# A change to a kernel

A Trainium2 kernel in Tile. Each change is traced through the code before it is run; then its result is given, and at the end why.

## The inputs

The reference program's inputs, by name, type and shape:

~~~text
x: float32 [16, 1024, 256]
adj: int32 [1024, 1024]
L0_gnn_W: float32 [256, 256]
L0_gnn_a: float32 [128]
L1_gnn_W: float32 [256, 256]
L1_gnn_a: float32 [512, 1]
L2_gnn_W: float32 [256, 256]
L2_gnn_a: float32 [4, 128]
L3_gnn_W: float32 [256, 256]
L3_gnn_a: float32 [512, 1]
~~~

## The kernel

This version passes the check below.

~~~python
import math
from contextlib import ExitStack
import concourse.bass as bass
import concourse.tile as tile
from concourse import mybir
from concourse._compat import with_exitstack
from concourse.masks import make_identity
F32 = mybir.dt.float32
BF16 = mybir.dt.bfloat16
I32 = mybir.dt.int32
U8 = mybir.dt.uint8
AF = mybir.ActivationFunctionType
ALU = mybir.AluOpType
AX = mybir.AxisListType
PSUM = bass.MemoryType.PSUM
P = 128
EPS = 1e-5
SHIFT = 60.0
EXP_SHIFT = math.exp(SHIFT)
STREAMS = 4
WBUFS = 19
PREPARATION = (0, 0, 1, 2, 3, 3, 4, 4, 5, 5, 5, 5, 6, 6, 7, 7, 8, 9)
LAYERS = [
    (4, 0.2, 0, 0),
    (1, 0.2, 0, 0),
    (4, 0.2, 128, 1),
    (1, 0.01, 0, 1),
]
@with_exitstack
def kernel_body(ctx: ExitStack, tc: tile.TileContext, x, adj, ws, avs, out):
    nc = tc.nc
    B, N, F = x.shape
    C = N // P
    K = F // P
    HALF = C // 2
    const = ctx.enter_context(tc.tile_pool(name="const", bufs=1))
    ident = const.tile([P, P], F32, name="ident")
    make_identity(nc, ident)
    neghalf = const.tile([P, C], F32, name="neghalf")
    nc.gpsimd.memset(neghalf, -0.5)
    half1 = const.tile([P, 1], F32, name="half1")
    nc.gpsimd.memset(half1, 0.5)
    ones = const.tile([P, P], F32, name="ones")
    nc.gpsimd.memset(ones, 1.0)
    masks = [const.tile([P, C, N], U8, name=f"mask{i}") for i in range(2)]
    wx = []
    for l, (H, _, _, _) in enumerate(LAYERS):
        wx.append(const.tile([P, K, F + 2 * H], F32, name=f"wx{l}"))
    nbias = [const.tile([P, 1], F32, name=f"nbias{l}") for l in range(len(LAYERS))]
    rbias = [const.tile([P, 1], F32, name=f"rbias{l}") for l in range(len(LAYERS))]
    with tc.tile_pool(name="wprep", bufs=2) as wp, tc.tile_pool(
        name="wpsum", bufs=2, space=PSUM
    ) as wps:
        for l, (H, slope, hs, _) in enumerate(LAYERS):
            D = F // H
            nc.sync.dma_start(out=wx[l][:, :, 0:F], in_=ws[l].rearrange("(k p) f -> p k f", p=P))
            a_bc = wp.tile([P, 2, H, D], F32, name="a_bc")
            for part in range(2):
                nc.scalar.dma_start(
                    out=a_bc[:, part],
                    in_=bass.AP(tensor=avs[l].tensor, offset=avs[l].offset + part * D,
                                ap=[[0, P], [hs, H], [1, D]]),
                )
            for k in range(K):
                for part in range(2):
                    prod = wp.tile([P, H, D], F32, name="prod")
                    nc.vector.tensor_mul(
                        prod, wx[l][:, k, 0:F].rearrange("p (h d) -> p h d", h=H), a_bc[:, part])
                    nc.vector.tensor_reduce(
                        wx[l][:, k, F + part * H:F + (part + 1) * H], prod, AX.X, ALU.add)
            sq = wp.tile([P, K, H], F32, name="sq")
            wd = wx[l][:, :, F + H:F + 2 * H]
            nc.vector.tensor_tensor(sq, wd, wd, op=ALU.mult)
            pn = wps.tile([P, H], F32, name="pn")
            for k in range(K):
                nc.tensor.matmul(pn, lhsT=ones, rhs=sq[:, k, :], start=(k == 0),
                                 stop=(k == K - 1))
            bound = wp.tile([P, 1], F32, name="bound")
            nc.vector.tensor_reduce(bound, pn, AX.X, ALU.max)
            nc.gpsimd.tensor_tensor(bound, bound, half1, op=ALU.pow)
            nc.vector.tensor_scalar(nbias[l], bound, -16.01 * slope, None, op0=ALU.mult)
            nc.vector.tensor_scalar(rbias[l], bound, -16.01 * (1.0 - slope), SHIFT,
                                    op0=ALU.mult, op1=ALU.add)
    with tc.tile_pool(name="mprep", bufs=2) as mp, tc.tile_pool(
        name="mpsum", bufs=2, space=PSUM
    ) as mps:
        identb = mp.tile([P, P], BF16, name="identb", bufs=1)
        nc.vector.tensor_copy(identb, ident)
        for ic in range(C):
            a_raw = mp.tile([P, N], I32, name="a_raw")
            nc.sync.dma_start(out=a_raw, in_=adj[ic * P:(ic + 1) * P, :])
            sgn = mp.tile([P, N], BF16, name="sgn")
            nc.vector.tensor_scalar(sgn, a_raw, -1.0, 1.0, op0=ALU.max, op1=ALU.min)
            pm = mps.tile([P, C, P], BF16, name="pm")
            for jc in range(C):
                nc.tensor.transpose(pm[:, jc, :], sgn[:, jc * P:(jc + 1) * P], identb)
            for m, op in ((0, ALU.is_gt), (1, ALU.not_equal)):
                nc.vector.tensor_scalar(masks[m][:, :, ic * P:(ic + 1) * P], pm, 0.0, None, op0=op)
    xpool = ctx.enter_context(tc.tile_pool(name="xpool", bufs=STREAMS))
    prep = ctx.enter_context(tc.tile_pool(name="prep", bufs=2))
    small = ctx.enter_context(tc.tile_pool(name="small", bufs=4))
    work = ctx.enter_context(tc.tile_pool(name="work", bufs=2))
    ps_g = ctx.enter_context(tc.tile_pool(name="ps_g", bufs=2, space=PSUM))
    ps_acc = ctx.enter_context(tc.tile_pool(name="ps_acc", bufs=2, space=PSUM))
    dram = ctx.enter_context(tc.tile_pool(name="dram", bufs=4, space=bass.MemoryType.DRAM))
    ps_p = ctx.enter_context(tc.tile_pool(name="ps_p", bufs=2, space=PSUM))
    L = len(LAYERS)
    steps = order_of_steps(B, L)
    xs = {}
    state = [dict() for _ in steps]
    def load(b):
        xs[b] = xpool.tile([P, C, F], F32, name="x")
        nc.sync.dma_start(out=xs[b], in_=x[b].rearrange("(c p) f -> p c f", p=P))
    def preparation(n):
        b, l = steps[n]
        H, slope, _, _ = LAYERS[l]
        D = F // H
        st = state[n]
        def stats(half):
            if half == 0:
                st["mv"] = small.tile([P, C, 2], F32, name="mv")
                st["bn"] = small.tile([P, C, 6], F32, name="bn")
            for c in range(half * HALF, (half + 1) * HALF):
                nc.vector.bn_stats(st["bn"][:, c, :], xs[b][:, c, :])
                nc.vector.bn_aggr(st["mv"][:, c, :], st["bn"][:, c, :])
            if half == 1:
                rstd = st["rstd"] = small.tile([P, C], F32, name="rstd")
                nc.gpsimd.tensor_scalar(rstd, st["mv"][:, :, 1], EPS, None, op0=ALU.add)
                nc.gpsimd.tensor_tensor(rstd, rstd, neghalf, op=ALU.pow)
                shift = st["shift"] = small.tile([P, C], F32, name="shift")
                nc.gpsimd.tensor_tensor(shift, st["mv"][:, :, 0], rstd, op=ALU.mult)
                nc.gpsimd.tensor_scalar(shift, shift, -1.0, None, op0=ALU.mult)
        def normalise(half):
            xn = st["xn", half] = prep.tile([P, HALF, F], F32, name="t4", bufs=3)
            for q in range(HALF):
                c = half * HALF + q
                nc.scalar.activation(xn[:, q, :], xs[b][:, c, :], AF.Identity,
                                     bias=st["shift"][:, c:c + 1], scale=st["rstd"][:, c:c + 1])
        def transpose(half, k):
            if k == 0:
                st["hT", half] = prep.tile([P, K, HALF * P], F32, name="hT")
            pt = ps_p.tile([P, HALF, P], F32, name="pp")
            for q in range(HALF):
                nc.tensor.transpose(pt[:, q, :], st["xn", half][:, q, k * P:(k + 1) * P], ident)
            nc.scalar.activation(st["hT", half][:, k, :], pt.rearrange("p q i -> p (q i)"),
                                 AF.Relu)
        def project(c):
            if c == 0:
                st["whx"] = prep.tile([P, C, H, D + 1], F32, name="whx", bufs=3)
                st["sd"] = small.tile([P, C, 2 * H], F32, name="sd")
            whx = st["whx"]
            half, q = divmod(c, HALF)
            pw = ps_p.tile([P, F + 2 * H], F32, name="pp")
            for k in range(K):
                nc.tensor.matmul(pw, lhsT=st["hT", half][:, k, q * P:(q + 1) * P],
                                 rhs=wx[l][:, k, :], start=(k == 0), stop=(k == K - 1))
            nc.scalar.activation(whx[:, c, :, D], pw[:, F + H:F + 2 * H], AF.Exp, bias=nbias[l],
                                 scale=slope)
            nc.scalar.activation(st["sd"][:, c, :], pw[:, F:F + 2 * H], AF.Copy)
            if H == 1:
                nc.scalar.activation(whx[:, c, 0, 0:D], pw[:, 0:D], AF.Copy,
                                     scale=whx[:, c, 0, D:D + 1])
            else:
                nc.scalar.activation(whx[:, c, :, 0:D],
                                     pw[:, 0:F].rearrange("p (h d) -> p h d", h=H), AF.Copy)
                nc.gpsimd.tensor_tensor(whx[:, c, :, 0:D], whx[:, c, :, 0:D],
                                        whx[:, c, :, D:D + 1].to_broadcast([P, H, D]),
                                        op=ALU.mult)
        def factors():
            sd = st["sd"]
            rcol = st["rcol"] = small.tile([P, C, H], F32, name="rcol")
            nc.scalar.activation(rcol, sd[:, :, H:2 * H], AF.Exp, bias=rbias[l],
                                 scale=1.0 - slope)
            gcol = st["gcol"] = small.tile([P, C, H], F32, name="gcol")
            nc.scalar.activation(gcol, sd[:, :, 0:H], AF.Exp, bias=rbias[l],
                                 scale=-(1.0 - slope))
            nc.gpsimd.tensor_scalar(gcol, gcol, EXP_SHIFT, None, op0=ALU.min)
        def rows():
            pt = ps_p.tile([C * H, P], F32, name="pp")
            nc.tensor.transpose(pt, st["gcol"].rearrange("p c h -> p (c h)"), ident)
            gT = small.tile([C * H, P], F32, name="gT", bufs=2)
            nc.scalar.activation(gT, pt, AF.Copy)
            st["grow"] = dram.tile([H, C, P], F32, name="grow")
            nc.sync.dma_start(out=st["grow"].rearrange("h c i -> c h i"), in_=gT)
        out = [lambda: stats(0), lambda: stats(1), lambda: normalise(0), lambda: normalise(1)]
        for half in range(2):
            out += [lambda half=half, k=k: transpose(half, k) for k in range(K)]
            out += [lambda c=c: project(c) for c in range(half * HALF, (half + 1) * HALF)]
        return list(zip(PREPARATION, out + [factors, rows], strict=True))
    def fetch(n, h):
        gs = state[n]["gs", h] = work.tile([P, N], F32, name="gs", bufs=2)
        nc.sync.dma_start(out=gs, in_=state[n]["grow"][h].rearrange("c i -> (c i)")
                          .partition_broadcast(P))
    def broadcast(n, h):
        g = state[n]["g", h] = ps_g.tile([P, N], F32, name="g")
        nc.scalar.activation(g, state[n]["gs", h], AF.Copy)
    def weights(n, h, jc):
        w = state[n]["w", h, jc] = work.tile([P, N], F32, name="w", bufs=WBUFS)
        nc.vector.scalar_tensor_tensor(w, state[n]["g", h], state[n]["rcol"][:, jc, h:h + 1],
                                       masks[LAYERS[steps[n][1]][3]][:, jc, :],
                                       op0=ALU.max, op1=ALU.mult)
    def aggregate(n, h, i0, per):
        H = LAYERS[steps[n][1]][0]
        D = F // H
        st = state[n]
        if h == 0 and i0 == 0:
            st["y"] = work.tile([P, C, H, D + 1], F32, name="y")
        acc = ps_acc.tile([P, per, D + 1], F32, name="acc")
        cols = P // 2 if H > 1 else P
        for q in range(per):
            for jc in range(C):
                for o in range((i0 + q) * P, (i0 + q + 1) * P, cols):
                    nc.tensor.matmul(acc[o % P:o % P + cols, q, :],
                                     lhsT=st["w", h, jc][:, o:o + cols],
                                     rhs=st["whx"][:, jc, h, :], start=(jc == 0),
                                     stop=(jc == C - 1))
        nc.scalar.activation(st["y"][:, i0:i0 + per, h, :], acc, AF.Copy)
    def finish(n):
        b, l = steps[n]
        H = LAYERS[l][0]
        D = F // H
        st = state[n]
        def views(half):
            s = slice(half * HALF, (half + 1) * HALF)
            return (xs[b][:, s, :].rearrange("p c (h d) -> p (c h) d", h=H),
                    st["y"][:, s, :, 0:D].rearrange("p c h d -> p (c h) d"),
                    st["r"][:, s, :].rearrange("p c h -> p (c h)"))
        def divide():
            st["r"] = small.tile([P, C, H], F32, name="r")
            nc.vector.reciprocal(st["r"], st["y"][:, :, :, D])
        def scaled(half):
            xh, yh, r = views(half)
            nc.gpsimd.tensor_tensor(yh, yh, r[:, :, None].to_broadcast([P, HALF * H, D]),
                                    op=ALU.mult)
            if l < L - 1:
                e = st["e", half] = prep.tile([P, HALF * H, D], F32, name="t4", bufs=3)
                nc.gpsimd.tensor_scalar(e, yh, 0.0, -3.0e38, op0=ALU.min, op1=ALU.max)
        def exponential(half):
            if l < L - 1:
                nc.scalar.activation(st["e", half], st["e", half], AF.Exp)
        def add(half):
            xh, yh, r = views(half)
            if l < L - 1:
                e = st["e", half]
                nc.vector.scalar_tensor_tensor(e, e, -1.0, yh, op0=ALU.add, op1=ALU.max)
                nc.gpsimd.tensor_add(xh, xh, e)
                return
            nc.vector.scalar_tensor_tensor(xh, yh, 0.0, xh, op0=ALU.max, op1=ALU.add)
            nc.sync.dma_start(
                out=out[b, half * HALF * P:(half + 1) * HALF * P, :].rearrange(
                    "(c p) f -> p c f", p=P), in_=xs[b][:, half * HALF:(half + 1) * HALF, :])
            if half == 1 and b + STREAMS < B:
                load(b + STREAMS)
        return [(0, divide), (0, lambda: scaled(0)), (1, lambda: scaled(1)),
                (1, lambda: exponential(0)), (2, lambda: exponential(1)),
                (2, lambda: add(0)), (3, lambda: add(1))]
    def groups(n):
        if LAYERS[steps[n][1]][0] == 1:
            return [(0, i, 1) for i in range(C)]
        return [(h, i, HALF) for h in range(LAYERS[steps[n][1]][0]) for i in (0, HALF)]
    tiles = [(n, h, jc) for n, (b, l) in enumerate(steps) for h in range(LAYERS[l][0])
             for jc in range(C)]
    place = {t: i for i, t in enumerate(tiles)}
    done = {"tiles": 0, "g": 0, "gs": 0, "free": 0, "prepared": 0, "wanted": 0}
    agenda = []
    def prepare(upto):
        while agenda and (agenda[0][0] <= upto or agenda[0][1] < done["wanted"]):
            _, n, piece, last = agenda.pop(0)
            piece()
            if last:
                done["prepared"] = n + 1
                fetch_heads()
    def plan(n, at):
        new = preparation(n)
        agenda.extend((at + k, n, piece, i == len(new) - 1) for i, (k, piece) in enumerate(new))
        agenda.sort(key=lambda a: a[:2])
    def fetch_heads():
        while done["gs"] < min(done["g"] + 2 * C, len(tiles)):
            n, h, _ = tiles[done["gs"]]
            if n >= done["prepared"]:
                break
            fetch(n, h)
            done["gs"] += C
    def emit_tiles(upto, must=False):
        while done["tiles"] < min(upto, len(tiles)):
            i = done["tiles"]
            while done["g"] <= min(i + C // 2, len(tiles) - 1):
                n, h, _ = tiles[done["g"]]
                if n >= done["prepared"]:
                    if i < done["g"] or not must:
                        break
                    done["wanted"] = n + 1
                    prepare(-1)
                broadcast(n, h)
                done["g"] += C
                fetch_heads()
            if i >= done["g"]:
                return
            weights(*tiles[i])
            done["tiles"] += 1
    for b in range(STREAMS):
        load(b)
    ready_at = [-1] * len(steps)
    last = {}
    for n, (b, l) in enumerate(steps):
        ready_at[n] = last.get(b % STREAMS, -9)
        last[b % STREAMS] = n
    for n in range(2):
        plan(n, -99)
        prepare(0)
    ending = []
    with tc.manual_schedule():
        for n in range(len(steps)):
            for k, (h, i0, per) in enumerate(groups(n)):
                if n + 2 < len(steps) and k == (0 if ready_at[n + 2] < n - 1 else 4):
                    plan(n + 2, 8 * n + k)
                emit_tiles(place[n, h, C - 1] + 1, must=True)
                aggregate(n, h, i0, per)
                if i0 + per == C:
                    done["free"] = place[n, h, C - 1] + 1
                while ending and ending[0][0] <= k:
                    ending.pop(0)[1]()
                prepare(8 * n + k)
                ahead = 4 if per > 1 else 2
                emit_tiles(min(done["tiles"] + ahead, done["free"] + WBUFS))
            for _, piece in ending:
                piece()
            ending = finish(n)
        for _, piece in ending:
            piece()
def order_of_steps(B, L):
    depth = B // STREAMS * L
    one = [[(k // L * STREAMS + s, k % L) for k in range(depth)] for s in range(STREAMS)]
    at = [0] * STREAMS
    turns = [0, 1, 2, 0, 3, 2] + [0, 1, 2, 3] * depth
    steps = []
    for s in turns:
        if at[s] < depth:
            steps.append(one[s][at[s]])
            at[s] += 1
    return steps
_OUT = ((16, 1024, 256), "float32")
def kernel(**inputs):
    import numpy as np
    import concourse.bacc as bacc
    from concourse.bass_utils import run_bass_kernel_spmd
    nc = bacc.Bacc("TRN2", target_bir_lowering=False, num_devices=1)
    arrays, aps = {}, {}
    for name, a in inputs.items():
        a = np.ascontiguousarray(a)
        arrays[f"in_{name}"] = a
        aps[name] = nc.dram_tensor(f"in_{name}", a.shape, mybir.dt.from_np(a.dtype),
                                   kind="ExternalInput").ap()
    out = nc.dram_tensor("out_0", _OUT[0], mybir.dt.from_np(np.dtype(_OUT[1])),
                         kind="ExternalOutput").ap()
    with tile.TileContext(nc) as tc:
        kernel_body(tc, aps["x"], aps["adj"], [aps[f"L{l}_gnn_W"] for l in range(4)],
                         [aps[f"L{l}_gnn_a"] for l in range(4)], out)
    r = run_bass_kernel_spmd(nc, [arrays], core_ids=[0])
    return r.results[0]["out_0"]
~~~

## The check

Each version is built for the chip and then run in the instruction-level simulator with its race detector on. The run must end, and the outputs must be finite and agree with the reference within bounds. A version can fail by a data race, a semaphore race, a deadlock, NaN or inf, wrong values, a read of memory that it has not written, or a refusal by the build. The simulator fills memory that was never written with NaN and refuses most reads of bytes that still belong to an earlier tile. Tile gives a tile its slot at its first write; tiles of one tag take their slots in the order in which the code first writes them, while other ready work may be reordered; a deadlock over slots is found when the kernel is built.

## Change 1, to the kernel above

~~~diff
--- before.py
+++ after.py
@@ -18,8 +18,11 @@
 SHIFT = 60.0
 EXP_SHIFT = math.exp(SHIFT)
 STREAMS = 4
-WBUFS = 19
-PREPARATION = (0, 0, 1, 2, 3, 3, 4, 4, 5, 5, 5, 5, 6, 6, 7, 7, 8, 9)
+WBUFS = 17
+PREPARATION = {
+    1: (0, (0, 0, 2, 3, 4, 4, 5, 5, 6, 6, 6, 6, 7, 7, 8, 8, 9, 10, 10, 12)),
+    4: (-4, (0, 0, 2, 3, 4, 4, 7, 7, 7, 7, 7, 7, 9, 9, 9, 9, 10, 11, 11, 13)),
+}
 LAYERS = [
     (4, 0.2, 0, 0),
     (1, 0.2, 0, 0),
@@ -96,7 +99,7 @@
                 nc.tensor.transpose(pm[:, jc, :], sgn[:, jc * P:(jc + 1) * P], identb)
             for m, op in ((0, ALU.is_gt), (1, ALU.not_equal)):
                 nc.vector.tensor_scalar(masks[m][:, :, ic * P:(ic + 1) * P], pm, 0.0, None, op0=op)
-    xpool = ctx.enter_context(tc.tile_pool(name="xpool", bufs=STREAMS))
+    xpool = ctx.enter_context(tc.tile_pool(name="xpool", bufs=STREAMS + 1))
     prep = ctx.enter_context(tc.tile_pool(name="prep", bufs=2))
     small = ctx.enter_context(tc.tile_pool(name="small", bufs=4))
     work = ctx.enter_context(tc.tile_pool(name="work", bufs=2))
@@ -109,7 +112,6 @@
     xs = {}
     state = [dict() for _ in steps]
     def load(b):
-        xs[b] = xpool.tile([P, C, F], F32, name="x")
         nc.sync.dma_start(out=xs[b], in_=x[b].rearrange("(c p) f -> p c f", p=P))
     def preparation(n):
         b, l = steps[n]
@@ -131,7 +133,7 @@
                 nc.gpsimd.tensor_tensor(shift, st["mv"][:, :, 0], rstd, op=ALU.mult)
                 nc.gpsimd.tensor_scalar(shift, shift, -1.0, None, op0=ALU.mult)
         def normalise(half):
-            xn = st["xn", half] = prep.tile([P, HALF, F], F32, name="t4", bufs=3)
+            xn = st["xn", half] = prep.tile([P, HALF, F], F32, name="xn")
             for q in range(HALF):
                 c = half * HALF + q
                 nc.scalar.activation(xn[:, q, :], xs[b][:, c, :], AF.Identity,
@@ -186,19 +188,29 @@
         for half in range(2):
             out += [lambda half=half, k=k: transpose(half, k) for k in range(K)]
             out += [lambda c=c: project(c) for c in range(half * HALF, (half + 1) * HALF)]
-        return list(zip(PREPARATION, out + [factors, rows], strict=True))
+        return [(begin[n] + k, piece) for k, piece in
+                zip(PREPARATION[H][1], out + [factors, rows, lambda: fetch_heads(n + 1), lambda: None],
+                    strict=True)]
     def fetch(n, h):
-        gs = state[n]["gs", h] = work.tile([P, N], F32, name="gs", bufs=2)
+        gs = state[n]["gs", h] = work.tile([P, N], F32, name="gs", bufs=1)
         nc.sync.dma_start(out=gs, in_=state[n]["grow"][h].rearrange("c i -> (c i)")
                           .partition_broadcast(P))
     def broadcast(n, h):
         g = state[n]["g", h] = ps_g.tile([P, N], F32, name="g")
         nc.scalar.activation(g, state[n]["gs", h], AF.Copy)
-    def weights(n, h, jc):
-        w = state[n]["w", h, jc] = work.tile([P, N], F32, name="w", bufs=WBUFS)
-        nc.vector.scalar_tensor_tensor(w, state[n]["g", h], state[n]["rcol"][:, jc, h:h + 1],
-                                       masks[LAYERS[steps[n][1]][3]][:, jc, :],
-                                       op0=ALU.max, op1=ALU.mult)
+    def weights(n, h, t):
+        H, _, _, mask = LAYERS[steps[n][1]]
+        st = state[n]
+        w = work.tile([P, N], F32, name="w", bufs=WBUFS)
+        if H > 1:
+            parts = [(t, 0, N)]
+        else:
+            parts = [(t % HALF * 2 + i, t // HALF * (N // 2), N // 2) for i in range(2)]
+        for i, (jc, o, size) in enumerate(parts):
+            st["w", h, jc, o] = w[:, i * size:(i + 1) * size]
+            nc.vector.scalar_tensor_tensor(
+                st["w", h, jc, o], st["g", h][:, o:o + size], st["rcol"][:, jc, h:h + 1],
+                masks[mask][:, jc, o:o + size], op0=ALU.max, op1=ALU.mult)
     def aggregate(n, h, i0, per):
         H = LAYERS[steps[n][1]][0]
         D = F // H
@@ -207,11 +219,12 @@
             st["y"] = work.tile([P, C, H, D + 1], F32, name="y")
         acc = ps_acc.tile([P, per, D + 1], F32, name="acc")
         cols = P // 2 if H > 1 else P
+        origin = 0 if H > 1 else i0 // HALF * (N // 2)
         for q in range(per):
             for jc in range(C):
                 for o in range((i0 + q) * P, (i0 + q + 1) * P, cols):
                     nc.tensor.matmul(acc[o % P:o % P + cols, q, :],
-                                     lhsT=st["w", h, jc][:, o:o + cols],
+                                     lhsT=st["w", h, jc, origin][:, o - origin:o - origin + cols],
                                      rhs=st["whx"][:, jc, h, :], start=(jc == 0),
                                      stop=(jc == C - 1))
         nc.scalar.activation(st["y"][:, i0:i0 + per, h, :], acc, AF.Copy)
@@ -233,7 +246,7 @@
             nc.gpsimd.tensor_tensor(yh, yh, r[:, :, None].to_broadcast([P, HALF * H, D]),
                                     op=ALU.mult)
             if l < L - 1:
-                e = st["e", half] = prep.tile([P, HALF * H, D], F32, name="t4", bufs=3)
+                e = st["e", half] = prep.tile([P, HALF * H, D], F32, name="e")
                 nc.gpsimd.tensor_scalar(e, yh, 0.0, -3.0e38, op0=ALU.min, op1=ALU.max)
         def exponential(half):
             if l < L - 1:
@@ -246,38 +259,42 @@
                 nc.gpsimd.tensor_add(xh, xh, e)
                 return
             nc.vector.scalar_tensor_tensor(xh, yh, 0.0, xh, op0=ALU.max, op1=ALU.add)
+        def store(half):
             nc.sync.dma_start(
                 out=out[b, half * HALF * P:(half + 1) * HALF * P, :].rearrange(
                     "(c p) f -> p c f", p=P), in_=xs[b][:, half * HALF:(half + 1) * HALF, :])
-            if half == 1 and b + STREAMS < B:
-                load(b + STREAMS)
+            after = by_last.index(b) + STREAMS + 1
+            if half == 1 and after < B:
+                allocate(after)
+                load(by_last[after])
         return [(0, divide), (0, lambda: scaled(0)), (1, lambda: scaled(1)),
                 (1, lambda: exponential(0)), (2, lambda: exponential(1)),
-                (2, lambda: add(0)), (3, lambda: add(1))]
+                (2, lambda: add(0)), (3, lambda: add(1))] + (
+                    [(4, lambda: store(0)), (5, lambda: store(1))] if l == L - 1 else [])
     def groups(n):
         if LAYERS[steps[n][1]][0] == 1:
             return [(0, i, 1) for i in range(C)]
         return [(h, i, HALF) for h in range(LAYERS[steps[n][1]][0]) for i in (0, HALF)]
-    tiles = [(n, h, jc) for n, (b, l) in enumerate(steps) for h in range(LAYERS[l][0])
-             for jc in range(C)]
+    tiles = [(n, h, t) for n, (b, l) in enumerate(steps) for h in range(LAYERS[l][0])
+             for t in range(C)]
     place = {t: i for i, t in enumerate(tiles)}
-    done = {"tiles": 0, "g": 0, "gs": 0, "free": 0, "prepared": 0, "wanted": 0}
+    done = {"tiles": 0, "g": 0, "gs": 0, "rows": 0, "free": 0, "prepared": 0}
     agenda = []
     def prepare(upto):
-        while agenda and (agenda[0][0] <= upto or agenda[0][1] < done["wanted"]):
+        while agenda and agenda[0][0] <= upto:
             _, n, piece, last = agenda.pop(0)
             piece()
             if last:
                 done["prepared"] = n + 1
-                fetch_heads()
-    def plan(n, at):
+    def plan(n):
         new = preparation(n)
-        agenda.extend((at + k, n, piece, i == len(new) - 1) for i, (k, piece) in enumerate(new))
+        agenda.extend((at, n, piece, i == len(new) - 1) for i, (at, piece) in enumerate(new))
         agenda.sort(key=lambda a: a[:2])
-    def fetch_heads():
-        while done["gs"] < min(done["g"] + 2 * C, len(tiles)):
+    def fetch_heads(below=0):
+        done["rows"] = max(done["rows"], below)
+        while done["gs"] < min(done["g"] + C, len(tiles)):
             n, h, _ = tiles[done["gs"]]
-            if n >= done["prepared"]:
+            if n >= done["rows"]:
                 break
             fetch(n, h)
             done["gs"] += C
@@ -289,8 +306,7 @@
                 if n >= done["prepared"]:
                     if i < done["g"] or not must:
                         break
-                    done["wanted"] = n + 1
-                    prepare(-1)
+                    prepare(max(a[0] for a in agenda if a[1] == n))
                 broadcast(n, h)
                 done["g"] += C
                 fetch_heads()
@@ -298,26 +314,42 @@
                 return
             weights(*tiles[i])
             done["tiles"] += 1
+    last, begin = {}, []
+    for n, (b, l) in enumerate(steps):
+        begin.append(8 * (n - 2) + PREPARATION[LAYERS[l][0]][0] if n > 1 else -99)
+        if b in last:
+            begin[n] = max(begin[n], 8 * (last[b] + 1) + 4)
+        if n > 2:
+            begin[n] = max(begin[n], begin[n - 1] + 4)
+        last[b] = n
+    by_last = sorted(range(B), key=last.get)
+    def allocate(i):
+        xs[by_last[i]] = xpool.tile([P, C, F], F32, name="x")
+    for i in range(STREAMS + 1):
+        allocate(i)
     for b in range(STREAMS):
         load(b)
-    ready_at = [-1] * len(steps)
-    last = {}
-    for n, (b, l) in enumerate(steps):
-        ready_at[n] = last.get(b % STREAMS, -9)
-        last[b % STREAMS] = n
-    for n in range(2):
-        plan(n, -99)
-        prepare(0)
+    planned = 0
+    def plan_up_to(now):
+        nonlocal planned
+        while planned < len(steps) and begin[planned] <= now:
+            plan(planned)
+            planned += 1
     ending = []
     with tc.manual_schedule():
+        for planned in (1, 2):
+            plan(planned - 1)
+            prepare(-1)
         for n in range(len(steps)):
+            if n == 1:
+                load(by_last[STREAMS])
             for k, (h, i0, per) in enumerate(groups(n)):
-                if n + 2 < len(steps) and k == (0 if ready_at[n + 2] < n - 1 else 4):
-                    plan(n + 2, 8 * n + k)
-                emit_tiles(place[n, h, C - 1] + 1, must=True)
+                plan_up_to(8 * n + k)
+                half = LAYERS[steps[n][1]][0] == 1
+                emit_tiles(place[n, h, HALF - 1 if half and i0 < HALF else C - 1] + 1, must=True)
                 aggregate(n, h, i0, per)
-                if i0 + per == C:
-                    done["free"] = place[n, h, C - 1] + 1
+                if i0 + per == C or (half and i0 + per == HALF):
+                    done["free"] = place[n, h, C - 1 if i0 + per == C else HALF - 1] + 1
                 while ending and ending[0][0] <= k:
                     ending.pop(0)[1]()
                 prepare(8 * n + k)
~~~

### Trace

1. Hunks in order.
 - `WBUFS` goes 19 → 17, and `PREPARATION` becomes a table per H with two more entries.
 - `xpool` goes 4 → 5 slots; the `tile()` call leaves `load` for `allocate`.
 - Tag `t4` (3 slots) splits into `xn` (2) and `e` (2). `gs` goes 2 → 1.
 - `preparation` returns absolute times from `begin` and ends with `fetch_heads(n + 1)` and an empty piece.
 - `weights` for H=1 packs two jc halves of 512 columns in each `w` tile; `aggregate` indexes with `origin`.
 - `store` is split from `add` and moved to k=4 and 5.
 - `wanted` goes away; `rows`, `begin`, `by_last` and `plan_up_to` appear. The first two preparations move inside `manual_schedule`.

2. SBUF space, in bytes per partition, padded to 32.
 - const: 512+32+32+512+16384+(2·2112+2·2080)+256 = 26112.
 - work: 17·4096 + 4096 + 2·8320 = 90368.
 - xpool: 5·8192 = 40960.
 - prep: 8192 + 8192 + hT 8192 + whx 24960 = 49536.
 - small: 4·960 + 1024 = 4864.
 - The sum is 211840. The Trainium skill's SBUF page leaves about 208 KiB, so about 1,000 remain. The old sum is also 211840 (−8192 for w, −4096 for gs, +8192 for x, +4096 for the split). It fits. PSUM stays g 4 + acc 2 + pp 2 = 8 banks.

3. Lengths under `strict=True`. The pieces are 4 + 2·(2+4) + factors, rows, fetch, empty = 20. Both tuples count 20. The build goes on.

4. The order of steps. n=0..9 are (0,0),(1,0),(2,0),(0,1),(3,0),(2,1),(0,2),(1,1),(2,2),(3,1). Then come (0,3) at 10, (1,2), (2,3) at 12, (3,2), (4,0) at 14, (1,3) at 15, (6,0) at 16, (3,3) at 17, (4,1), (5,0) at 19. `by_last` is 0,2,1,3,4,6,5,7,8,10,9,11,12,14,13,15.

5. Is every `xs[b]` allocated and loaded before `stats`? Five are allocated: 0,2,1,3,4. Loads run 0,1,2,3, then 4 at n=1. Slots go by first write, so the differing call order has no effect.
 - b=0 ends at step 10; in step 11 at k=5 `after` = 5, so image 6 loads. `begin[16]` = 8·14−4 = 108, which is step 13.
 - b=2 (step 13, k=5) brings in image 5, whose `begin[19]` is 132, step 16.
 - Middle: b=4 ends at 26 and brings in image 10 in step 27; step 32 begins at 236, step 29.
 - Last: b=15 gives `after` = 20, no load.
 Each new load follows both stores of a finished image in the code, so a slot is released by earlier instructions.

6. Can a preparation read x before the residual add? `begin[n] = max(begin[n], 8 * (last[b] + 1) + 4)`, and `add(1)` runs at k=3 of step last+1. `plan_up_to` plans only once `begin` has come, so a forced `prepare` cannot reach an unplanned step. For n=3 begin is 12, step 1 k=4, after step 0's add at k=3. This closes.

7. Can `max(a[0] for a in agenda if a[1] == n)` meet an empty agenda? It runs only for an unprepared n. Begins are −4, 12, 16, 28, 36, 40, 52, 56, 64, 68 for n=2..11, all at or below 8n. The empty last piece sets `prepared`, so an unprepared, planned n still has it queued. For n=6 it stands at 36+13 = 49; at time 48 the call forces up to 49. With `must`, an i ≥ `done["g"]` belongs to the step being run, which is planned. Last pieces also keep step order, since begins differ by at least 4 and ends by 12 or 13.

8. `gs` with one slot. `while done["gs"] < min(done["g"] + C, ...)` fetches only when gs equals g, so every earlier `gs` has its `broadcast` already in the code. Does `broadcast` always find its `gs`? `prepared > n` implies `fetch_heads(n + 1)` ran, after `rows`. If the slot was held then, the `fetch_heads()` after the next broadcast takes it. At start step 0 fetches head 0 (gs=8), and step 1's call does nothing; the first broadcast sets g=8 and fetches (0,1). Every key exists.

9. `xn` with 2 slots. Each step uses half 0 from +2 to its transposes at +4, and half 1 from +3 to +6 (H=1) or +7 (H=4). The next step begins at least 4 later: its half 0 at +6 finds half 0 free. Its half 1 at +7 ties with H=4's transposes at +7. `agenda.sort(key=lambda a: a[:2])` puts the lower n first, so the release stands earlier in the code. This is the tightest place, and the sort closes it.
 `hT`: H=4 half 0 is read until +7 and half 1 until +9; the next step's first writes are at least at +8 and +10. Free.

10. `e`: written at k=0 and 1, last read by `add` at k=2 and 3; two slots suffice. `y`: n is read until n+1 k=3, before y(n+2). `whx` with 3 slots: whx(n) is first written at the earliest at 8(n−2)+3, and step n−3 aggregates end before 8(n−2). `rcol`, `gcol` and `sd` have 4 slots against about three live steps.

11. H=1 weights. t=0: jc 0 and 1, o=0; t=3: jc 6 and 7, o=0; t=4: jc 0 and 1, o=512; t=7: jc 6 and 7, o=512. All 16 keys are made once. `aggregate` i0=0: origin 0, columns 0–127. i0=3: 384–511. i0=4: origin 512, o−origin=0. i0=7: 896−512 = 384..512, inside the view. Needed tiles: i0<4 waits for `place[n, 0, 3] + 1`, later ones for all 8. Only jc, o and mask are sliced, all alike, so the products match the old ones. Operands: g in PSUM, mask and scalar in SBUF, one PSUM input; legal by the PSUM page of the Trainium skill.

12. `w` with 17 slots. Optional emission stops at `free + 17`. After i0=3 in an H=1 step `free` becomes place of t=3 plus one; tiles 0–3 hold only columns 0–511, already consumed. Forced emission reaches at most 8m+8 with `free` at least 8m. At the start 17 tiles at most stand before any release. No wait points forward.

13. `g` with 2 slots: head m is broadcast no earlier than i = 8m−4, when head m−2's weights are all in the code. Names: `begin`, `by_last`, `planned` (with `nonlocal`) and `fetch_heads` are bound before their first call; `out` in `store` is the outer output. `store` reads x after `add`, a dependency Tile tracks.

14. Weighing. No slot wait points at a later instruction, no key is missing, and the space equals the old total. The riskiest access is the second `xn` half of a following step, closed by the sort on (time, n); next is the single `gs`, closed by the `done["g"] + C` bound. How the builder treats the first preparations inside `manual_schedule` is not printed. The forecast is a pass.

Verdict before the run: it passes the check (chance of passing: 88 in 100).

### Result

The version passed the check. It also gave the right result on a Trainium2 chip.

## Why change 1 passed

A near version deadlocked:

~~~text
DeadlockException: Deadlock detected!
Tile pp_441 (needed by I-442, InstMatmult from kernel.py::146) is waiting for a slot of tag 'pp' (without tag= or offset=, a tile's tag is its name) of pool 'ps_p' (bufs=2); all of that tag's slots are held by pp_428, pp_434.
Tile xn_422 (needed by I-423, InstActivation from kernel.py::139) is waiting for a slot of tag 'xn' (without tag= or offset=, a tile's tag is its name) of pool 'prep' (bufs=2); all of that tag's slots are held by xn_412, xn_417.
If the tiles on a line above must be live at the same time, raise bufs= for their tag or give some of them another tag.
  line 387, in kernel: with tile.TileContext(nc) as tc:
~~~

From that version to this one:

~~~diff
--- before.py
+++ after.py
@@ -189,8 +189,6 @@
             out += [lambda half=half, k=k: transpose(half, k) for k in range(K)]
             out += [lambda c=c: project(c) for c in range(half * HALF, (half + 1) * HALF)]
-        begin, at = PREPARATION[H]
-        begin = max(begin + 8 * (n - 2), ready[n]) if n > 1 else -99
-        return [(begin + k, piece) for k, piece in
-                zip(at, out + [factors, rows, lambda: fetch_heads(n + 1), lambda: None],
+        return [(begin[n] + k, piece) for k, piece in
+                zip(PREPARATION[H][1], out + [factors, rows, lambda: fetch_heads(n + 1), lambda: None],
                     strict=True)]
     def fetch(n, h):
@@ -317,8 +315,11 @@
             weights(*tiles[i])
             done["tiles"] += 1
-    first, last, ready = {}, {}, [0] * len(steps)
+    last, begin = {}, []
     for n, (b, l) in enumerate(steps):
-        first.setdefault(b, n)
-        ready[n] = 8 * (last[b] + 1) + 4 if b in last else -99
+        begin.append(8 * (n - 2) + PREPARATION[LAYERS[l][0]][0] if n > 1 else -99)
+        if b in last:
+            begin[n] = max(begin[n], 8 * (last[b] + 1) + 4)
+        if n > 2:
+            begin[n] = max(begin[n], begin[n - 1] + 4)
         last[b] = n
     by_last = sorted(range(B), key=last.get)
@@ -332,12 +333,12 @@
     def plan_up_to(now):
         nonlocal planned
-        while planned < len(steps) and (
-                planned < 2 or max(ready[planned], 8 * (planned - 2) - 4) <= now):
+        while planned < len(steps) and begin[planned] <= now:
             plan(planned)
             planned += 1
     ending = []
     with tc.manual_schedule():
-        plan_up_to(-99)
-        prepare(0)
+        for planned in (1, 2):
+            plan(planned - 1)
+            prepare(-1)
         for n in range(len(steps)):
             if n == 1:
~~~

Most fragile place: two preparations sharing the two `xn` slots and two `pp` slots under a fixed order. The rule comes from the message plus the printed order: a slot must not depend on an instruction queued behind its waiter.

The near version planned steps 0 and 1 together, both at -99, and `prepare(0)` interleaved them. The printed offsets give four `normalise` calls, then step 0's two half-0 transposes, then step 1's. Spacing five ids per `normalise` back from `xn_422` gives: an earlier tile for step 0 half 0, `xn_412` step 1 half 0, `xn_417` step 0 half 1, `xn_422` step 1 half 1.

`pp_428` and `pp_434` are then step 0's transposes, which free the earliest `xn`. `pp_441` is step 1's first transpose, the first of the two that release `xn_412`. It needs a `pp` slot, but the `AF.Relu` copies that empty both stand behind I-423 on the scalar queue, and I-423 waits for `xn_412`. This id mapping is inferred, but fits every number.

This version's loop `plan(planned - 1)` then `prepare(-1)` drains step 0 before step 1 is planned. For later steps `begin[n - 1] + 4` does the same work. Without it steps 3 and 4 would both begin at 12 (not run). Ties at +6 and +7 then put the older step's transposes first through the sort.

The trace in hindsight. Step 9 decided it, choosing the right tag and, for later steps, the right guard. It is false in one claim: "The next step begins at least 4 later". `begin[0]` and `begin[1]` are both -99, since the spacing applies only for `n > 2`. The start is safe through the separate `prepare(-1)` drain, which the trace never quotes. That is exactly where the near version deadlocked, and the cycle through `pp` and the scalar queue was not traced. Step 14 left open the first preparations inside `manual_schedule`; the pass settles that doubt. Step 7 repeats the same false claim in "begins differ by at least 4"; for steps 0 and 1 the order of the last pieces holds through the same drain. The byte total, step order and printed begins in steps 2, 4, 5 and 7 recount correctly.

To carry over. When a change re-times software-pipelined pieces under a fixed schedule, write out the start as well as the steady state, and follow each slot wait through the queue of the engine that must free the other pool's slots.
